# A change to a kernel

A Trainium2 kernel in raw Bass. Each change is traced through the code before it is run; then its result is given, and at the end why.

## The inputs

The reference program's inputs, by name, type and shape:

~~~text
x: float32 [16, 128, 512]
ctx_2048: float32 [16, 128, 512]
L0_xattn_w: float32 [512]
L0_xattn_u: float32 [512]
L0_ffn_gate_w: float32 [8, 512]
L0_ffn_expert_gate_w: float32 [8, 256, 512]
L0_ffn_expert_up_w: float32 [8, 256, 512]
L0_ffn_expert_down_w: float32 [8, 512, 256]
L0_ffn_shared_gate_w: float32 [1024, 512]
L0_ffn_shared_up_w: float32 [1024, 512]
L0_ffn_shared_down_w: float32 [512, 1024]
L0_ffn_shared_expert_gate_w: float32 [1, 512]
~~~

## The kernel

This version passes the check below. Parts that the changes do not touch are left out, as marked.

~~~python
from contextlib import ExitStack
import concourse.bass as bass
from concourse import mybir
F32, F16, I32, U32 = mybir.dt.float32, mybir.dt.float16, mybir.dt.int32, mybir.dt.uint32
ALU, ACT, AX = mybir.AluOpType, mybir.ActivationFunctionType, mybir.AxisListType
ds = bass.ds
P = 128
B, T, H = 16, 128, 512
E, IE, IS, TOPK = 8, 256, 1024, 2
HC = H // P
IC = IE // P
SU = IS // IE
NSLOT = (TOPK * B * T + E * (P - 1)) // P
GUW, DW = HC * 2 * IE, IC * H
UW = GUW + DW
LAG = 3
NX = LAG + 1
NB = 6
SPLIT0 = 1
XS = 1024.0
EPS = 1e-5
RN = E + 1
SHARED, ROUTER = E, E + 1
S_GU, S_D, TANH, KAPPA, YINV = range(5)
HI_LO = [(0, 0), (0, 1), (1, 0)]
WKV0 = E * UW
SH0 = WKV0 + 4 * 2 * H
N_EXP = SU * B
GATHERS = 4
PADS = B * T
TOP_STEPS, GATE_STEPS, NORM_STEPS, SCALE_STEPS = 5, 1, 4, 10
CONSTS, WKVC = 17, 6
RT_EXP, RT_MASK = 2, 5
def wait_from(eng, sem, value):
    if not (isinstance(value, int) and value <= 0):
        eng.wait_ge(sem, value)
def span(ap, start, n):
    return ap[:, start:start + n] if isinstance(start, int) else ap[:, ds(start, n)]
def rows(dram, t):
    return dram[t * P:(t + 1) * P, :] if isinstance(t, int) else dram[ds(t * P, P), :]
def turns(eng, turn):
    for i in range(SPLIT0):
        turn(i)
    turn(SPLIT0, shared_split=0)
    turn(SPLIT0 + 1, shared_split=2)
    turn(LAG, j=0, se=0)
    turn(LAG + 1, j=1, se=1, he=0)
    with eng.Fori(LAG + 2, LAG + E - 1) as i:
        turn(i, j=i - LAG, se=i - LAG, he=i - (LAG + 1), le=i - (LAG + 2))
    turn(LAG + E - 1, j=E - 1, he=E - 2, le=E - 3)
    turn(LAG + E, j=E, le=E - 2)
    with eng.Fori(LAG + E + 1, B - 1) as i:
        turn(i, j=i - LAG)
    turn(B - 1, j=B - 1 - LAG)
class Link:
    def __init__(self, eng, sem):
        self.eng, self.sem, self.n = eng, sem, 0
    def __call__(self, ins):
        self.n += 1
        ins.then_inc(self.sem, 1)
        self.eng.wait_ge(self.sem, self.n)
def build(nc, x, ctx_t, wu, wr, wgu, wd, out):
    ctx = ExitStack()
    with ctx:
        def sb(name, shape, dt=F32):
            return ctx.enter_context(nc.sbuf_tensor(name, shape, dt))
        def bank(name):
            return ctx.enter_context(nc.psum_tensor(name, [P, 512], F32))
        def sems(names):
            return [ctx.enter_context(nc.semaphore(n)) for n in names.split()]
        xn_dram = nc.dram_tensor("xn_rows", (B * T + P, H), F32).ap()
        ids_dram = nc.dram_tensor("slots", (NSLOT * P, 2), I32).ap()
# ... lines 73 to 95 left out
        eidi, idsi, wsl = sb("eidi", [P, NSLOT], I32), sb("idsi", [P, NSLOT], I32), sb("wsl", [P, NSLOT])
        idx = [sb(f"idx{i}", [P, 1], I32) for i in range(GATHERS)]
        adx = [sb(f"adx{i}", [P, 1], I32) for i in range(2)]
        iota8, iotaj, restart = sb("iota8", [P, E]), sb("iotaj", [P, NSLOT]), sb("restart", [P, E * B])
        gy = sb("gy", [P, 2])
        def taken(n, at=[0]):
            at[0] += n
            return cb[:, at[0] - n:at[0]]
# ... lines 104 to 110 left out
        late = [(B - NB + k) % NB for k in range(NB)]
        xg = [xb[:, k * H:(k + 1) * H] for k in late[0:GATHERS]]
        ye = [xb[:, k * H:(k + 1) * H] for k in late[GATHERS:]]
        xe = [kb[:, :].bitcast(F16), xnb[:, :].bitcast(F16)]
        KT, YT, XT, LG = bank("KT"), bank("YT"), bank("XT"), bank("LG")
        GU = [bank("GU0"), bank("GU1")]
        HT, DN = bank("HT"), bank("DN")
# ... lines 118 to 120 left out
        consts, tables, tables_act = sems("consts tables tables_act")
        stat1, agg1, norm1, k_rdy, k_t, kp1, exps, v1, v2 = sems(
            "stat1 agg1 norm1 k_rdy k_t kp1 exps v1 v2")
        scans, nd, rcp, ymul, y_rdy, y_t, x1_rdy, stat2, agg2, norm2 = sems(
            "scans nd rcp ymul y_rdy y_t x1_rdy stat2 agg2 norm2")
# ... lines 126 to 135 left out
        def wkv(t, r, n=1):
            if isinstance(t, int):
                return wall[:, WKV0 + ((t % 2) * 4 + r) * H:WKV0 + ((t % 2) * 4 + r + n) * H]
            return wall[:, ds((t % 2) * (4 * H) + (WKV0 + r * H), n * H)]
        def wkv_chunk(t, r, c):
            off = WKV0 + r * H + c * T
            if isinstance(t, int):
                return wall[:, (t % 2) * 4 * H + off:(t % 2) * 4 * H + off + T]
            return wall[:, ds((t % 2) * (4 * H) + off, T)]
        def part(buf, t):
            return buf[:, (t % 2) * H:(t % 2 + 1) * H] if isinstance(t, int) else buf[:, ds((t % 2) * H, H)]
        def xrow(t):
            return span(xb, (t % NB) * H, H)
        def xt_row(t, lo):
            return span(xt, (t % NX) * (2 * H) + lo * H, H)
        def split(base, off, n):
            return wall16[:, 2 * base + off:2 * base + off + n] if isinstance(base, int) \
                else wall16[:, ds(base * 2 + off, n)]
        def gate_up(base, lo, c, n=1):
            return split(base, lo * GUW + c * 2 * IE, n * 2 * IE)
        def down(base, lo, c, n=1):
            return split(base, 2 * GUW + lo * DW + c * H, n * H)
        def scale(row, k):
            return span(scl, row * 5 + k, 1)
        def sh_base(s):
            return SH0 + s * UW
        def plain(eng):
            eng.sem_inc(waited, 1)
        block = ctx.enter_context(nc.Block())
        @block.sync
        def _(sp):
# ... lines 167 to 175 left out
            def store_xn(t):
                sp.wait_ge(xn_rdy, t + 1)
                plain(sp)
                sp.dma_start(rows(xn_dram, t), xnb[:]).then_inc(xn_st, 16)
            def store_sum(j):
                sp.wait_ge(dn_free, j + 1)
                plain(sp)
                wait_from(sp, out_st, j * 16)
                plain(sp)
                sp.dma_start(rows(out, j), xrow(j)).then_inc(out_st, 16)
            def load_expert(e):
# ... lines 187 to 189 left out
                sp.wait_ge(w_lo, SU)
                src = (wgu[e], wd[e]) if isinstance(e, int) else tuple(
                    w[ds(e, 1), :, :].rearrange("a p n -> (a p) n") for w in (wgu, wd))
                sp.dma_start(span(wall, base, GUW), src[0]).then_inc(e_ld, 16)
# ... lines 194 to 206 left out
            sp.dma_start(out[PADS:PADS + P, :], yb[:]).then_inc(ids_zst, 16)
            def turn(i, j=None, se=None, he=None, le=None, shared_split=None):
                is_first, is_last = isinstance(i, int) and i == 0, isinstance(i, int) and i == B - 1
                if not is_first and not is_last:
                    load(i + 1)
                if se is not None:
                    load_expert(se)
                if not is_first:
                    store_xn(i - 1)
                if j is not None and not (isinstance(j, int) and j == 0):
                    store_sum(j - 1)
            turns(sp, turn)
            store_xn(B - 1)
            sp.wait_ge(y_rdy, B)
            load_expert(E - 1)
            for j in range(B - LAG - 1, B - 1):
                store_sum(j)
            sp.wait_ge(scattered, TOPK * B * 16)
# ... lines 225 to 230 left out
        def _(pool):
# ... lines 232 to 254 left out
            assert link.n == CONSTS
            def norm(t, k, stats_rdy, steps, used):
                pool.wait_ge(stats_rdy, t + 1)
                wait_from(pool, used, t)
                plain(pool)
                nc.gpsimd.tensor_scalar(nrm[:, k, 0:1], mv[:, k, 1:2], EPS, None, ALU.add).then_inc(steps, 1)
                nc.gpsimd.tensor_scalar(nrm[:, k, 1:2], mv[:, k, 0:1], -1.0, None, ALU.mult).then_inc(steps, 1)
                pool.wait_ge(steps, t * NORM_STEPS + 2)
                nc.gpsimd.tensor_tensor(nrm[:, k, 2:3], nrm[:, k, 0:1], mhalf[:], ALU.pow).then_inc(steps, 1)
                pool.wait_ge(steps, t * NORM_STEPS + 3)
                nc.gpsimd.tensor_tensor(nrm[:, k, 3:4], nrm[:, k, 1:2], nrm[:, k, 2:3], ALU.mult).then_inc(steps, 1)
            def second_product(t):
                pool.wait_ge(exps, t + 1)
                nc.gpsimd.tensor_tensor(wkv(t, 3), wkv(t, 2), part(cb, t), ALU.mult).then_inc(v2, 1)
            def expert_lo(e, k):
                raw = (e + 1) * UW + k * (GUW // 2)
                hi, lo = (gate_up(e * UW, q, 0, HC) if k < 2 else down(e * UW, q, 0, IC) for q in range(2))
                if k == 0:
                    pool.wait_ge(w_ws, e * 3 + 3)
                if k < 2:
                    half = GUW // 2
                    hi, lo = split(e * UW, k * half, half), split(e * UW, GUW + k * half, half)
                ins = nc.gpsimd.tensor_tensor(lo, span(wall, raw, GUW // 2), hi, ALU.subtract)
                if k == 2:
                    ins.then_inc(w_lo, 1)
            def scales(k, row):
                base = 0 if isinstance(k, int) and k == 0 else k * SCALE_STEPS + 1
                TS, n = nc.gpsimd.tensor_scalar, 0
                def step(ins, wait=True):
                    nonlocal n
                    n += 1
                    ins.then_inc(scale_step, 1)
                    if wait:
                        pool.wait_ge(scale_step, base + n)
                        plain(pool)
                pool.wait_ge(exponents, k * 3 + 3)
                plain(pool)
                field = [scf[:, 4 + f:5 + f] for f in range(5)]
                e_gu, e_d, h_gu, h_d, tmp = (scf[:, c:c + 1] for c in (0, 1, 2, 3, 9))
                step(TS(scf[:, 0:4], sci[:, 0:4], 1.0, None, ALU.mult))
                step(TS(scf[:, 4:6], scf[:, 2:4], -1.0, 205.0, ALU.mult, ALU.add), False)
                step(TS(field[TANH], h_gu, 38.0, None, ALU.add), False)
                step(TS(tmp, h_gu, 2.0, 83.0, ALU.mult, ALU.add), False)
                step(TS(field[YINV], e_gu, -84.0, None, ALU.add))
                step(nc.gpsimd.tensor_tensor(field[KAPPA], tmp, e_gu, ALU.subtract), False)
                step(nc.gpsimd.tensor_tensor(field[YINV], field[YINV], h_d, ALU.add))
                step(TS(field[YINV], field[YINV], 0.0, 254.0, ALU.max, ALU.min))
                step(TS(sci[:, 4:9], scf[:, 4:9], float(1 << 23), None, ALU.mult))
                step(pool.tensor_copy(span(scl, row * 5, 5).bitcast(I32), sci[:, 4:9]))
                assert n == SCALE_STEPS
            norm(0, 0, agg1, norm1, k_rdy)
            scales(0, ROUTER)
            nc.gpsimd.tensor_scalar(scale(ROUTER, YINV), scale(ROUTER, TANH), 2.0, None,
                                    ALU.mult).then_inc(scale_step, 1)
            def turn(i, j=None, se=None, he=None, le=None, shared_split=None):
                if le is not None:
                    expert_lo(le, 0)
                if not (isinstance(i, int) and i == 0):
                    norm(i - 1, 1, agg2, norm2, xn_rdy)
                second_product(i)
                if le is not None:
                    expert_lo(le, 1)
                    expert_lo(le, 2)
                if se is not None:
                    scales(se + 2, se)
                if not (isinstance(i, int) and i == B - 1):
                    norm(i + 1, 0, agg1, norm1, k_rdy)
                if shared_split == 0:
                    scales(1, SHARED)
            turns(pool, turn)
            norm(B - 1, 1, agg2, norm2, xn_rdy)
            scales(E + 1, E - 1)
            pool.wait_ge(ids_zst, 48)
            pool.wait_ge(rt_pos, 1)
            for t in range(B):
                for k in range(TOPK):
                    pool.indirect_dma_start(ids_dram, bass.IndirectOffsetOnAxis(ap=posi[:, k, t:t + 1], axis=0),
                                            pairs[:, k, t, :], None).then_inc(scattered, 16)
            for k in range(3):
                expert_lo(E - 1, k)
            pool.wait_ge(ids_rdy, 2)
            pool.wait_ge(xn_st, 16 * B)
            pool.wait_ge(out_st, 16 * (B - 2))
            def gather_tile(j, r):
                if not isinstance(j, int):
                    pool.wait_ge(gather[r], (j - r) // GATHERS * 16)
                elif j >= GATHERS:
                    pool.wait_ge(gather[r], j // GATHERS * 16)
                pool.tensor_copy(idx[r][:], span(idsi, j, 1)).then_inc(idx_rdy, 1)
                wait_from(pool, g_t, j - GATHERS + 1)
                plain(pool)
                pool.wait_ge(idx_rdy, j + 1)
                plain(pool)
                pool.indirect_dma_start(xg[r], None, xn_dram, bass.IndirectOffsetOnAxis(ap=idx[r][:, 0:1], axis=0)
                                        ).then_inc(gather[r], 16)
            def add_rows(j, r):
                wait_from(pool, added, j * 16)
                plain(pool)
                pool.tensor_copy(adx[r][:], span(idsi, j, 1)).then_inc(adx_rdy, 1)
                pool.wait_ge(dn_free, j + (B + 1))
                plain(pool)
                pool.wait_ge(adx_rdy, j + 1)
                plain(pool)
                pool.indirect_dma_start(out, bass.IndirectOffsetOnAxis(ap=adx[r][:, 0:1], axis=0), ye[r], None,
                                        compute_op=ALU.add).then_inc(added, 16)
            for j in range(GATHERS - 1):
                gather_tile(j, j)
            gather_tile(GATHERS - 1, GATHERS - 1)
            pool.wait_ge(out_st, 16 * B)
            add_rows(0, 0)
            with pool.Fori(1, (NSLOT - GATHERS) // GATHERS + 1) as m:
                for r in range(GATHERS):
                    gather_tile(m * GATHERS + r, r)
                    add_rows(m * GATHERS + (r - (GATHERS - 1)), (r + 1) % 2)
            for j in range(NSLOT // GATHERS * GATHERS, NSLOT):
                gather_tile(j, j % GATHERS)
                add_rows(j - (GATHERS - 1), (j + 1) % 2)
            for j in range(NSLOT - (GATHERS - 1), NSLOT):
                add_rows(j, j % 2)
        @block.scalar
        def _(act):
            def square(src, junk, n, out1):
                nc.scalar.activation(junk, src, ACT.Square, accum_out=out1).then_inc(sq, 1)
            act.wait_ge(consts, CONSTS)
            nc.scalar.activation(warm[:], mhalf[:], ACT.Tanh).then_inc(tables_act, 1)
            act.wait_ge(tables, WKVC)
            nc.scalar.activation(wkvc[:, 6, :], wkvc[:, 5, :], ACT.Exp).then_inc(tables_act, 1)
            act.wait_ge(small_ld, 32)
            square(wr_raw[:], junk[:, 0:HC * RN], HC * RN, ssqe[:, 0:1])
            def first_norm(t):
                act.wait_ge(norm1, (t + 1) * NORM_STEPS)
                wait_from(act, k_t, t)
                plain(act)
                nc.scalar.activation(kb[:], xrow(t), ACT.Identity, bias=nrm[:, 0, 3:4],
                                     scale=nrm[:, 0, 2:3]).then_inc(k_rdy, 1)
            def second_norm(t):
                act.wait_ge(norm2, (t + 1) * NORM_STEPS)
                wait_from(act, xn_t, t)
                wait_from(act, xn_st, 16 * t)
                if isinstance(t, int) and t == 0:
                    act.wait_ge(ids_zst, 48)
                plain(act)
                nc.scalar.activation(xnb[:], xrow(t), ACT.Identity, bias=nrm[:, 1, 3:4],
                                     scale=nrm[:, 1, 2:3]).then_inc(xn_rdy, 1)
            def both_exps(t):
                act.wait_ge(kp1, t + 1)
                wait_from(act, ymul, t - 1)
                plain(act)
                for c in range(HC):
                    nc.scalar.activation(wkv_chunk(t, 2, c), wkv_chunk(t, 1, c), ACT.Exp, bias=wkvc[:, 4, c:c + 1])
                nc.scalar.activation(wkv(t, 0), wkv(t, 1), ACT.Exp).then_inc(exps, 1)
            def act_hi(t):
                act.wait_ge(xn_t, t + 1)
                if not isinstance(t, int) or t >= NX:
                    act.wait_ge(gu, (t - NX + 1) * SU)
                plain(act)
                nc.scalar.activation(xt_row(t, 0), XT[:], ACT.Copy, scale=XS).then_inc(x_hi, 1)
            def router_out(t):
                act.wait_ge(logits, t + 1)
                wait_from(act, top, t * TOP_STEPS)
                nc.scalar.activation(lgt[:], LG[:, 0:RN], ACT.Copy, scale=scale(ROUTER, YINV)).then_inc(lg_rdy, 1)
                act.wait_ge(lg_rdy, t + 1)
                wait_from(act, gated, t * GATE_STEPS)
                nc.scalar.activation(sg[:], lgt[:, E:E + 1], ACT.Tanh, scale=0.5).then_inc(gate_tanh, 1)
            def unit_tanh(n, par, row):
                act.wait_ge(gu, n + 1)
                wait_from(act, h_rdy, n - 1)
                plain(act)
                nc.scalar.activation(th[par][:], GU[par][:, 0:IE], ACT.Tanh, scale=scale(row, TANH)).then_inc(tanh, 1)
            def unit_hi(n, par):
                act.wait_ge(h_t, n + 1)
                wait_from(act, dn, n - 1)
                nc.scalar.activation(hx[par][:, 0:IE], HT[:, 0:IE], ACT.Copy).then_inc(h_hi, 1)
            def shared_square(s):
                act.wait_ge(sh_ld[s], 32)
                wait_from(act, sq_sum, 1)
                raw = (4 + s) * UW
                square(span(wall, raw, GUW), span(wall, s * UW, GUW), GUW, ssq[:, s:s + 1])
                square(span(wall, raw + GUW, DW), span(wall, s * UW + GUW, DW), DW, ssq[:, SU + s:SU + s + 1])
            def shared_hi(s):
                raw = (4 + s) * UW
                act.wait_ge(scale_step, 2 * SCALE_STEPS + 1)
                nc.scalar.activation(gate_up(sh_base(s), 0, 0, HC), span(wall, raw, GUW), ACT.Copy,
                                     scale=scale(SHARED, S_GU)).then_inc(w_hi, 1)
                nc.scalar.activation(down(sh_base(s), 0, 0, IC), span(wall, raw + GUW, DW), ACT.Copy,
                                     scale=scale(SHARED, S_D)).then_inc(w_hi, 1)
# ... lines 441 to 449 left out
            def expert_piece(e, k):
                half = GUW // 2
                raw = span(wall, (e + 1) * UW + k % 3 * half, half)
                if k == 0:
                    act.wait_ge(scale_step, e * SCALE_STEPS + (3 * SCALE_STEPS + 1))
                    plain(act)
                    act.wait_ge(w_lo, e + SU)
                    plain(act)
                if k < 3:
                    hi = split(e * UW, k * half, half) if k < 2 else down(e * UW, 0, 0, IC)
                    nc.scalar.activation(hi, raw, ACT.Copy, scale=scale(e, S_GU if k < 2 else S_D)).then_inc(w_hi, 1)
                else:
                    act.wait_ge(w_hi, e * 3 + (2 * SU + 2 + k - 3))
                    plain(act)
                    nc.scalar.activation(raw, raw, ACT.Copy, scale=scale(e, S_GU if k < 5 else S_D)).then_inc(w_ws, 1)
            first_norm(0)
            act.wait_ge(scale_step, SCALE_STEPS + 1)
            nc.scalar.activation(wr_hl[:, 0, :], wr_raw[:], ACT.Copy, scale=scale(ROUTER, S_GU)).then_inc(w_hi, 1)
            def turn(i, j=None, se=None, he=None, le=None, shared_split=None):
                is_first, is_last = isinstance(i, int) and i == 0, isinstance(i, int) and i == B - 1
                n = None if j is None else j * SU
                def square_(k):
                    if se is not None:
                        expert_square(se, k)
                def piece(k):
                    if he is not None:
                        expert_piece(he, k)
                if n is not None and not (isinstance(j, int) and j == 0):
                    unit_hi(n - 1, 1)
                both_exps(i)
                if n is not None:
                    unit_tanh(n, 0, SHARED)
                square_(0)
                if not is_first:
                    second_norm(i - 1)
                square_(1)
                if n is not None:
                    unit_hi(n, 0)
                    square_(2)
                    unit_tanh(n + 1, 1, SHARED)
                piece(0)
                if not is_first:
                    act_hi(i - 1)
                if n is not None:
                    unit_hi(n + 1, 1)
                    piece(1)
                    unit_tanh(n + 2, 0, SHARED)
                    piece(2)
                    unit_hi(n + 2, 0)
                piece(3)
                if not is_first:
                    router_out(i - 1)
                piece(4)
                if n is not None:
                    unit_tanh(n + 3, 1, SHARED)
                if not is_last:
                    first_norm(i + 1)
                piece(5)
                if is_first:
                    shared_square(0)
                    shared_square(1)
                if shared_split is not None:
                    if shared_split == 0:
                        shared_square(2)
                        shared_square(3)
                    shared_hi(shared_split)
                    shared_hi(shared_split + 1)
            turns(act, turn)
            def shared_tile(j, beside=lambda u: None):
                n = SU * j
                unit_hi(n - 1, 1)
                for u in range(SU):
                    unit_tanh(n + u, u % 2, SHARED)
                    beside(u)
                    if u < SU - 1:
                        unit_hi(n + u, u % 2)
            def last_of_mix(u):
                if u == 0:
                    second_norm(B - 1)
                if u == 1:
                    act_hi(B - 1)
                if u == 2:
                    router_out(B - 1)
                    for k in range(3):
                        expert_square(E - 1, k)
                if u == 3:
                    expert_piece(E - 1, 0)
                    expert_piece(E - 1, 1)
            shared_tile(B - LAG, last_of_mix)
            act.wait_ge(rt, RT_EXP)
            nc.scalar.activation(r_d, r_d, ACT.Exp).then_inc(rt_exp, 1)
            nc.scalar.activation(r_m, r_m, ACT.Exp).then_inc(rt_exp, 1)
            shared_tile(B - LAG + 1, lambda u: expert_piece(E - 1, 2 + u))
            for j in range(B - LAG + 2, B):
                shared_tile(j)
            def gathered_hi(j, r):
                act.wait_ge(g_t, j + 1)
                wait_from(act, gu, N_EXP + j - 1)
                nc.scalar.activation(xe[r][:, 0:H], XT[:], ACT.Copy, scale=XS).then_inc(g_hi, 1)
            def expert_unit(j, r, ahead=True):
                e = act.value_load(span(eidi[0:1, :], j, 1), min_val=0, max_val=E - 1)
                unit_hi(N_EXP + j - 1, (N_EXP + 1 + r) % 2)
                if ahead:
                    gathered_hi(j + 1, 1 - r)
                unit_tanh(N_EXP + j, (N_EXP + r) % 2, e)
            act.wait_ge(rt_pos, 2)
            gathered_hi(0, 0)
            expert_unit(0, 0)
            with act.Fori(0, (NSLOT - 3) // 2) as m:
                expert_unit(m * 2 + 1, 1)
                expert_unit(m * 2 + 2, 0)
            expert_unit(NSLOT - 2, 1)
            expert_unit(NSLOT - 1, 0, ahead=False)
            unit_hi(N_EXP + NSLOT - 1, 0)
        @block.tensor
        def _(pe):
            def transposes(dst, src, n, done):
                for c in range(n):
                    ins = nc.tensor.transpose(dst[:, c * P:(c + 1) * P], src[:, c * P:(c + 1) * P], ident[:])
                ins.then_inc(done, 1)
            def keys_t(t):
                pe.wait_ge(k_rdy, t + 1)
                wait_from(pe, kp1, t)
                transposes(KT, kb, HC, k_t)
            def y_back(t):
                pe.wait_ge(y_rdy, t + 1)
                wait_from(pe, x1_rdy, t)
                transposes(YT, yb, HC, y_t)
            def xn_t_(t):
                pe.wait_ge(xn_rdy, t + 1)
                wait_from(pe, x_lo, t)
                transposes(XT, xnb, HC, xn_t)
            def router(t, sums_before=None):
                pe.wait_ge(x_lo, t + 1)
                if isinstance(t, int) and t == 0:
                    pe.wait_ge(wr_lo, 1)
                wait_from(pe, lg_rdy, t)
                if sums_before is not None:
                    pe.wait_ge(sq_red, sums_before)
                for m in range(3 * HC):
                    c, (xp, wp) = m // 3, HI_LO[m % 3]
                    ins = nc.tensor.matmul(LG[:, 0:RN], span(xt, (t % NX) * (2 * H) + (xp * H + c * P), P),
                                           wr_hl[:, wp, c * RN:(c + 1) * RN], start=m == 0, stop=m == 3 * HC - 1)
                ins.then_inc(logits, 1)
            def sum_squares(k, squares, routed):
                pe.wait_ge(sq, squares)
                wait_from(pe, lg_rdy, routed)
                if isinstance(k, int) and k == 1:
                    nc.tensor.matmul(LG[:, 0:2 * SU], ones[:], ssq[:], start=True, stop=True).then_inc(sq_sum, 1)
                    return
                nc.tensor.matmul(LG[:, 0:2], ones[:], ssqe[:, 0:2], start=True, stop=False)
                nc.tensor.matmul(LG[:, 0:2], ones[:], ssqe[:, 2:4], start=False, stop=True).then_inc(sq_sum, 1)
            def products(par, lhs, base, first, last):
                for m in range(first, last):
                    c, (xp, wp) = m // 3, HI_LO[m % 3]
                    ins = nc.tensor.matmul(GU[par][:], lhs(xp, c), gate_up(base, wp, c), start=m == 0,
                                           stop=m == 3 * HC - 1)
                return ins
            def hidden_t(n, par):
                pe.wait_ge(h_rdy, n + 1)
                wait_from(pe, h_lo, n)
                transposes(HT, hb[par], IC, h_t)
            def down_products(n, par, base, start, stop, sums):
                pe.wait_ge(h_lo, n + 1)
                if start:
                    wait_from(pe, dn_free, sums)
                for m in range(3 * IC):
                    c, (hp, wp) = m // 3, HI_LO[m % 3]
                    ins = nc.tensor.matmul(DN[:], hx[par][:, hp * IE + c * P:hp * IE + (c + 1) * P],
                                           down(base, wp, c), start=start and m == 0, stop=stop and m == 3 * IC - 1)
                ins.then_inc(dn, 1)
            def unit(n, par, lhs, base, before, between=None):
                wait_from(pe, h_rdy, n - 1)
                products(par, lhs, base, 0, 6)
                if before is not None:
                    down_products(n - 2, par, *before)
                if not (isinstance(n, int) and n == 0):
                    hidden_t(n - 1, 1 - par)
                if between is not None:
                    between()
                products(par, lhs, base, 6, 3 * HC).then_inc(gu, 1)
            def shared_down(j, u):
                return sh_base(u), u == 0, u == SU - 1, j
            def shared_units(j, beside=lambda u: None):
                lhs = lambda xp, c: span(xt, (j % NX) * (2 * H) + (xp * H + c * P), P)
                for u in range(SU):
                    if isinstance(j, int) and j == 0:
                        pe.wait_ge(w_lo, u + 1)
                    if u >= 2:
                        before = shared_down(j, u - 2)
                    else:
                        before = None if isinstance(j, int) and j == 0 else shared_down(j - 1, SU - 2 + u)
                    unit(SU * j + u, u % 2, lhs, sh_base(u), before)
                    beside(u)
            pe.wait_ge(consts, CONSTS)
            sum_squares(0, 1, 0)
            keys_t(0)
            def turn(i, j=None, se=None, he=None, le=None, shared_split=None):
                is_first, is_last = isinstance(i, int) and i == 0, isinstance(i, int) and i == B - 1
                if j is None:
                    if not is_first:
                        xn_t_(i - 1)
                        router(i - 1, {1: 1, SPLIT0 + 1: 2}.get(i))
                    keys_t(i + 1)
                    y_back(i)
                    if shared_split == 0:
                        sum_squares(1, 2 * SU + 1, i)
                else:
                    def beside(u):
                        if u == 1:
                            xn_t_(i - 1)
                            if se is not None:
                                sum_squares(se + 2, se * 3 + (2 * SU + 4), i - 1)
                        if u == 2:
                            router(i - 1, None if se is None else se + 3)
                    shared_units(j, beside)
                    if not is_last:
                        keys_t(i + 1)
                    y_back(i)
            turns(pe, turn)
            def last_of_mix(u):
                if u == 1:
                    xn_t_(B - 1)
                if u == 2:
                    router(B - 1)
                    sum_squares(1 + E, 2 * SU + 1 + 3 * E, B)
            shared_units(B - LAG, last_of_mix)
            def route_sums(u):
                if u > 0:
                    return
                pe.wait_ge(rt, RT_MASK)
                pe.wait_ge(sq_red, E + 2)
                nc.tensor.matmul(KT[:, 0:B * E], tri[:], r_mask, start=True, stop=True)
                nc.tensor.matmul(LG[:, 0:B * E], ones[:], r_mask, start=True, stop=True).then_inc(rt_sums, 1)
            shared_units(B - LAG + 1, route_sums)
            for j in range(B - LAG + 2, B):
                shared_units(j)
            pe.wait_ge(ids_f, 2)
            nc.tensor.transpose(KT[:, 0:NSLOT], ids_float, ident[0:NSLOT, 0:NSLOT])
            nc.tensor.transpose(KT[:, NSLOT:2 * NSLOT], ids_weight, ident[0:NSLOT, 0:NSLOT]).then_inc(ids_t, 1)
            def gathered_t(j, r):
                pe.wait_ge(gather[r], 16 * (j // GATHERS + 1) if isinstance(j, int)
                           else ((j - r) // GATHERS) * 16 + 16)
                wait_from(pe, g_lo, j)
                transposes(XT, xg[r], HC, g_t)
            def expert_of(j):
                return pe.value_load(span(eidi[0:1, :], j, 1), min_val=0, max_val=E - 1) * UW
            def expert_unit(j, r, ahead=True):
                base = expert_of(j)
                if isinstance(j, int) and j < 2:
                    before = shared_down(B - 1, SU - 2 + j)
                else:
                    before = (expert_of(j - 2), True, True, j + (B - 2))
                pe.wait_ge(g_lo, j + 1)
                unit(N_EXP + j, r % 2, lambda xp, c: xe[r % 2][:, xp * H + c * P:xp * H + (c + 1) * P], base, before,
                     (lambda: gathered_t(j + 1, (r + 1) % GATHERS)) if ahead else None)
            pe.wait_ge(w_lo, SU + E)
            pe.wait_ge(rt_pos, 2)
            gathered_t(0, 0)
            for j in range(GATHERS):
                expert_unit(j, j)
            with pe.Fori(1, (NSLOT - GATHERS) // GATHERS + 1) as m:
                for r in range(GATHERS):
                    expert_unit(m * GATHERS + r, r)
            for j in range(NSLOT // GATHERS * GATHERS, NSLOT):
                expert_unit(j, j % GATHERS, ahead=j < NSLOT - 1)
            n = N_EXP + NSLOT
            down_products(n - 2, n % 2, expert_of(NSLOT - 2), True, True, B + NSLOT - 2)
# ... lines 718 to 720 left out
        def _(dve):
            TT, STT = nc.vector.tensor_tensor, nc.vector.scalar_tensor_tensor
            def grid(ap):
                return ap.rearrange("p (c t) -> p c t", t=T)
            def keys(t):
                dve.wait_ge(k_t, t + 1)
                wait_from(dve, ymul, t - 1)
                TT(wkv(t, 1), KT[:], growth[:], ALU.subtract).then_inc(kp1, 1)
            def scan_e(t):
                dve.wait_ge(x_ld, t * 32 + 32)
                dve.wait_ge(exps, t + 1)
                TT(wkv(t, 1), wkv(t, 0), part(cb, t), ALU.mult).then_inc(v1, 1)
                dve.wait_ge(v1, t + 1)
                nc.vector.tensor_tensor_scan(wkv(t, 0), decay[:], wkv(t, 0), 0.0, ALU.mult, ALU.add).then_inc(scans, 1)
            def scan_ev(t):
                nc.vector.tensor_tensor_scan(wkv(t, 1), decay[:], wkv(t, 1), 0.0, ALU.mult, ALU.add).then_inc(scans, 1)
            def add_now(t):
                dve.wait_ge(scans, t * 2 + 2)
                dve.wait_ge(v2, t + 1)
                now, before = grid(wkv(t, 2, 2))[:, :, 1:T], grid(wkv(t, 0, 2))[:, :, 0:T - 1]
                TT(now, now, before, ALU.add).then_inc(nd, 1)
            def reciprocals(t, first):
                if first == 0:
                    dve.wait_ge(nd, t + 1)
                for c in range(first, first + 2):
                    a = wkv_chunk(t, 2, c)
                    nc.vector.reciprocal(a, a).then_inc(rcp, 1)
            def quotient(t):
                dve.wait_ge(rcp, t * HC + HC)
                wait_from(dve, y_t, t)
                if isinstance(t, int) and t == 0:
                    dve.wait_ge(ids_zst, 48)
                TT(yb[:], wkv(t, 3), wkv(t, 2), ALU.mult).then_inc(ymul, 1)
                dve.wait_ge(ymul, t + 1)
                nc.vector.tensor_scalar(grid(yb[:])[:, :, 0:1], grid(part(cb, t))[:, :, 0:1], 1.0, None,
                                        ALU.mult).then_inc(y_rdy, 1)
            def stats(t, k, stat, agg, used):
# ... lines 758 to 762 left out
                nc.vector.bn_aggr(mv[:, k, :], st6[:, k, :]).then_inc(agg, 1)
            def stats1(t):
                dve.wait_ge(x_ld, t * 32 + 32)
                stats(t, 0, stat1, agg1, norm1)
            def residual(t):
                dve.wait_ge(y_t, t + 1)
                TT(xrow(t), YT[:], xrow(t), ALU.add).then_inc(x1_rdy, 1)
                dve.wait_ge(x1_rdy, t + 1)
                stats(t, 1, stat2, agg2, norm2)
            def act_lo(t):
                dve.wait_ge(x_hi, t + 1)
                STT(xt_row(t, 1), XT[:], XS, xt_row(t, 0), ALU.mult, ALU.subtract).then_inc(x_lo, 1)
            def top2_gate(t):
                dve.wait_ge(lg_rdy, t + 1)
                plain(dve)
                nc.vector.max(mx8[:], lgt[:, 0:E]).then_inc(top, 1)
                dve.wait_ge(top, t * TOP_STEPS + 1)
                plain(dve)
                nc.vector.max_index(ix8[:], mx8[:], lgt[:, 0:E]).then_inc(top, 1)
                dve.wait_ge(gate_tanh, t + 1)
                nc.vector.tensor_scalar(span(gate, t, 1), sg[:], 0.5, 0.5, ALU.mult, ALU.add).then_inc(gated, 1)
                nc.vector.tensor_scalar(span(lga, t * E, E), lgt[:, 0:E], 1.0, None, ALU.mult).then_inc(top, 1)
                nc.vector.tensor_scalar(span(mxa, t * TOPK, TOPK), mx8[:, 0:TOPK], 1.0, None,
                                        ALU.mult).then_inc(top, 1)
                dve.wait_ge(top, t * TOP_STEPS + 2)
                nc.vector.tensor_scalar(span(ixa, t * TOPK, TOPK), ix8[:, 0:TOPK], 1.0, None,
                                        ALU.mult).then_inc(top, 1)
            def read_sums(k):
                if not isinstance(k, int) or k > 0:
                    dve.wait_ge(scale_step, k * SCALE_STEPS + 1)
                    plain(dve)
                dve.wait_ge(sq_sum, k + 1)
                plain(dve)
                if isinstance(k, int) and k == 1:
                    ins = nc.vector.tensor_reduce(scw[:], LG[:, 0:2 * SU].rearrange("p (a s) -> p a s", s=SU),
                                                  AX.X, ALU.max)
                else:
                    ins = nc.vector.tensor_copy(scw[:], LG[:, 0:2])
                ins.then_inc(sq_red, 1)
                dve.wait_ge(sq_red, k + 1)
                TS = nc.vector.tensor_scalar
                TS(sci[:, 0:2], scw[:].bitcast(I32), 23, None, ALU.logical_shift_right).then_inc(exponents, 1)
                dve.wait_ge(exponents, k * 3 + 1)
                TS(sci[:, 2:4], sci[:, 0:2], 1, None, ALU.add).then_inc(exponents, 1)
                dve.wait_ge(exponents, k * 3 + 2)
                TS(sci[:, 2:4], sci[:, 2:4], 1, None, ALU.logical_shift_right).then_inc(exponents, 1)
# ... lines 809 to 815 left out
            def hidden(n, par, row):
                dve.wait_ge(tanh, n + 1)
                STT(th[par][:], th[par][:], 1.0, GU[par][:, 0:IE], ALU.add, ALU.mult).then_inc(a1, 1)
                dve.wait_ge(a1, n + 1)
                wait_from(dve, h_t, n - 1)
                STT(hb[par][:], th[par][:], scale(row, KAPPA), GU[par][:, IE:2 * IE], ALU.mult,
                    ALU.mult).then_inc(h_rdy, 1)
            def hidden_lo(n, par):
                dve.wait_ge(h_hi, n + 1)
                TT(hx[par][:, IE:2 * IE], HT[:, 0:IE], hx[par][:, 0:IE], ALU.subtract).then_inc(h_lo, 1)
            def accumulate(j):
                dve.wait_ge(gated, j * GATE_STEPS + GATE_STEPS)
                dve.wait_ge(scale_step, 2 * SCALE_STEPS + 1)
                TT(gy[:, 0:1], span(gate, j, 1), scale(SHARED, YINV), ALU.mult).then_inc(gyr, 1)
                dve.wait_ge(dn, j * SU + SU)
                dve.wait_ge(gyr, j + 1)
                STT(xrow(j), DN[:], gy[:, 0:1], xrow(j), ALU.mult, ALU.add).then_inc(dn_free, 1)
            dve.wait_ge(consts, CONSTS)
            stats1(0)
            dve.wait_ge(small_ld, 32)
            link = Link(dve, tables)
            w, u = wu_sb[:, 0:HC], wu_sb[:, HC:2 * HC]
            k_ = [wkvc[:, r, :] for r in range(8)]
            link(nc.vector.tensor_scalar(k_[0], w, 0.0, None, ALU.max))
            link(nc.vector.tensor_scalar(k_[1], k_[0], -1.0, None, ALU.mult))
            link(TT(k_[2], u, k_[1], ALU.max))
            link(TT(k_[3], k_[1], k_[2], ALU.subtract))
            link(TT(k_[4], u, k_[0], ALU.add))
            link(nc.vector.tensor_scalar(k_[5], w, 0.0, None, ALU.min))
            assert link.n == WKVC
            dve.wait_ge(tables_act, 2)
            for c in range(HC):
                link(nc.vector.tensor_scalar(growth[:, c * T:(c + 1) * T], decay[:, c * T:(c + 1) * T],
                                             k_[0][:, c:c + 1], k_[3][:, c:c + 1], ALU.mult, ALU.subtract))
            for c in range(HC):
                link(nc.vector.tensor_scalar(decay[:, c * T:(c + 1) * T], decay[:, c * T:(c + 1) * T],
                                             0.0, k_[6][:, c:c + 1], ALU.is_gt, ALU.mult))
            read_sums(0)
            dve.wait_ge(w_hi, 1)
            STT(wr_hl[:, 1, :], wr_raw[:], scale(ROUTER, S_GU), wr_hl[:, 0, :], ALU.mult,
                ALU.subtract).then_inc(wr_lo, 1)
            def turn(i, j=None, se=None, he=None, le=None, shared_split=None):
                is_first, is_last = isinstance(i, int) and i == 0, isinstance(i, int) and i == B - 1
                n = None if j is None else j * SU
                later = n is not None and not (isinstance(j, int) and j == 0)
                keys(i)
                if later:
                    hidden_lo(n - 1, 1)
                if not is_first:
                    residual(i - 1)
                if n is not None:
                    hidden(n, 0, SHARED)
                scan_e(i)
                if n is not None:
                    hidden_lo(n, 0)
                scan_ev(i)
                if n is not None:
                    hidden(n + 1, 1, SHARED)
                if later:
                    accumulate(j - 1)
                add_now(i)
                if n is not None:
                    hidden_lo(n + 1, 1)
                if se is not None:
                    read_sums(se + 2)
                reciprocals(i, 0)
                if not is_first:
                    act_lo(i - 1)
                if n is not None:
                    hidden(n + 2, 0, SHARED)
                reciprocals(i, 2)
                if n is not None:
                    hidden_lo(n + 2, 0)
                if not is_last:
                    stats1(i + 1)
                quotient(i)
                if n is not None:
                    hidden(n + 3, 1, SHARED)
                if not is_first:
                    top2_gate(i - 1)
                if shared_split is not None:
                    if shared_split == 0:
                        read_sums(1)
                    shared_lo(shared_split)
                    shared_lo(shared_split + 1)
            turns(dve, turn)
            def shared_tile(j, beside=lambda u: None):
                n = SU * j
                hidden_lo(n - 1, 1)
                for u in range(SU):
                    hidden(n + u, u % 2, SHARED)
                    if u == 1:
                        accumulate(j - 1)
                    beside(u)
                    if u < SU - 1:
                        hidden_lo(n + u, u % 2)
            def last_of_mix(u):
                if u == 0:
                    residual(B - 1)
                if u == 1:
                    act_lo(B - 1)
                if u == 2:
                    top2_gate(B - 1)
                    read_sums(E + 1)
            shared_tile(B - LAG, last_of_mix)
            step = Link(dve, rt)
            def te(ap):
                return ap.rearrange("p (t e) -> p t e", t=B)
            def et(ap):
                return ap.rearrange("p (e t) -> p e t", e=E)
            def choice(k, buf):
                return buf[:, :].rearrange("p (t k) -> p t k", k=TOPK)[:, :, k:k + 1]
            def route_choices():
                dve.wait_ge(top, TOP_STEPS * B)
                step(TT(te(r_d), te(lga[:]), choice(0, mxa).to_broadcast([P, B, E]), ALU.subtract))
                step(TT(r_m.rearrange("p (t k) -> p t k", k=TOPK), mxa[:, :].rearrange("p (t k) -> p t k", k=TOPK),
                        choice(0, mxa).to_broadcast([P, B, TOPK]), ALU.subtract))
                assert step.n == RT_EXP
                for k, one in enumerate((r_one0, r_one1)):
                    step(TT(te(one), iota8[:].unsqueeze(1).to_broadcast([P, B, E]),
                            choice(k, ixa).to_broadcast([P, B, E]), ALU.is_equal))
                step(TT(r_mask, r_one0, r_one1, ALU.add))
                assert step.n == RT_MASK
                dve.wait_ge(rt_exp, 2)
                step(nc.vector.tensor_reduce(r_sum, te(r_d), AX.X, ALU.add))
                step(nc.vector.reciprocal(r_inv, r_sum))
                for k in range(TOPK):
                    step(TT(pairs[:, k, :, 1:2].bitcast(F32), choice(k, r_m), r_inv.unsqueeze(2), ALU.mult))
            def route_slots():
                dve.wait_ge(rt_sums, 1)
                step(nc.vector.tensor_copy(et(r_tot), LG[:, 0:B * E].rearrange("p (t e) -> p e t", t=B)))
                step(nc.vector.tensor_tensor_scan(r_incl, restart[:], r_tot, 0.0, ALU.mult, ALU.add))
                step(TT(r_tot, r_incl, r_tot, ALU.subtract))
                count = et(r_incl)[:, :, B - 1:B]
                step(nc.vector.tensor_scalar(r_cnt.unsqueeze(2), count, float(P - 1), None, ALU.add))
                step(nc.vector.tensor_scalar(r_cnt, r_cnt, P.bit_length() - 1, None, ALU.logical_shift_right))
                step(nc.vector.tensor_copy(r_tiles, r_cnt))
                step(nc.vector.tensor_tensor_scan(r_end, ones[:, 0:E], r_tiles, 0.0, ALU.mult, ALU.add))
                step(TT(r_off, r_end, r_tiles, ALU.subtract))
                step(STT(et(r_tot), r_off.unsqueeze(2).to_broadcast([P, E, B]), float(P), et(r_tot),
# ... lines 956 to 966 left out
            route_choices()
            shared_tile(B - LAG + 1, lambda u: route_slots() if u == 0 else None)
            for j in range(B - LAG + 2, B):
                shared_tile(j)
            dve.wait_ge(ids_ld, 16)
# ... lines 972 to 976 left out
            def gathered_lo(j, r):
                dve.wait_ge(g_hi, j + 1)
                STT(xe[r][:, H:2 * H], XT[:], XS, xe[r][:, 0:H], ALU.mult, ALU.subtract).then_inc(g_lo, 1)
            def expert_rows(j, r):
                e = dve.value_load(span(eidi[0:1, :], j, 1), min_val=0, max_val=E - 1)
                if isinstance(j, int) and j < 2:
                    dve.wait_ge(out_st, 16 * B)
                else:
                    dve.wait_ge(added, j * 16 - 16)
                dve.wait_ge(dn, j + (N_EXP + 1))
                nc.vector.tensor_scalar(ye[r], DN[:], scale(e, YINV), span(wsl, j, 1), ALU.mult,
                                        ALU.mult).then_inc(dn_free, 1)
            def expert_unit(j, r, ahead=True):
                e = dve.value_load(span(eidi[0:1, :], j, 1), min_val=0, max_val=E - 1)
                hidden_lo(N_EXP + j - 1, 1 - r)
                if ahead:
                    gathered_lo(j + 1, 1 - r)
                if isinstance(j, int) and j == 1:
                    accumulate(B - 1)
                if not (isinstance(j, int) and j < 2):
                    expert_rows(j - 2, r)
                hidden(N_EXP + j, r, e)
            dve.wait_ge(rt_pos, 2)
            gathered_lo(0, 0)
            for j in range(4):
                expert_unit(j, j % 2)
            with dve.Fori(2, NSLOT // 2) as m:
                expert_unit(m * 2, 0)
                expert_unit(m * 2 + 1, 1)
# ... lines 1006 to 1009 left out
def kernel(**inputs):
    import numpy as np
    from concourse import bacc
    from concourse.bass_utils import run_bass_kernel_spmd
    def halves(gate, up):
        both = np.stack([gate.reshape(-1, IE, HC, P), up.reshape(-1, IE, HC, P)], axis=1)
        return both.transpose(0, 4, 3, 1, 2).reshape(-1, P, GUW)
    def downs(w):
        return w.reshape(-1, H, IC, P).transpose(0, 3, 2, 1).reshape(-1, P, DW)
# ... lines 1019 to 1033 left out
    aps = {n: nc.dram_tensor(n, v.shape, F32, kind="ExternalInput").ap() for n, v in arrays.items()}
    out = nc.dram_tensor("out", (B * T + P, H), F32, kind="ExternalOutput").ap()
# ... lines 1036 to 1039 left out
~~~

## The check

Each version is built for the chip and then run in the instruction-level simulator with its race detector on. The run must end, and the outputs must be finite and agree with the reference within bounds. A version can fail by a data race, a semaphore race, a deadlock, NaN or inf, wrong values, a read of memory that it has not written, or a refusal by the build. The simulator fills memory that was never written with NaN and refuses most reads of bytes that still belong to an earlier tile.

## Change 1, to the kernel above

~~~diff
--- before.py
+++ after.py
@@ -315,10 +315,10 @@
                 if le is not None:
                     expert_lo(le, 1)
                     expert_lo(le, 2)
+                if not (isinstance(i, int) and i == B - 1):
+                    norm(i + 1, 0, agg1, norm1, k_rdy)
                 if se is not None:
                     scales(se + 2, se)
-                if not (isinstance(i, int) and i == B - 1):
-                    norm(i + 1, 0, agg1, norm1, k_rdy)
                 if shared_split == 0:
                     scales(1, SHARED)
             turns(pool, turn)
@@ -357,19 +357,20 @@
                 plain(pool)
                 pool.indirect_dma_start(out, bass.IndirectOffsetOnAxis(ap=adx[r][:, 0:1], axis=0), ye[r], None,
                                         compute_op=ALU.add).then_inc(added, 16)
-            for j in range(GATHERS - 1):
-                gather_tile(j, j)
-            gather_tile(GATHERS - 1, GATHERS - 1)
+            for j in range(GATHERS + 1):
+                gather_tile(j, j % GATHERS)
             pool.wait_ge(out_st, 16 * B)
-            add_rows(0, 0)
-            with pool.Fori(1, (NSLOT - GATHERS) // GATHERS + 1) as m:
+            for j in range(GATHERS + 1, 2 * GATHERS):
+                gather_tile(j, j % GATHERS)
+                add_rows(j - (GATHERS + 1), (j + 1) % 2)
+            with pool.Fori(2, (NSLOT - GATHERS) // GATHERS + 1) as m:
                 for r in range(GATHERS):
                     gather_tile(m * GATHERS + r, r)
-                    add_rows(m * GATHERS + (r - (GATHERS - 1)), (r + 1) % 2)
+                    add_rows(m * GATHERS + (r - (GATHERS + 1)), (r + 1) % 2)
             for j in range(NSLOT // GATHERS * GATHERS, NSLOT):
                 gather_tile(j, j % GATHERS)
-                add_rows(j - (GATHERS - 1), (j + 1) % 2)
-            for j in range(NSLOT - (GATHERS - 1), NSLOT):
+                add_rows(j - (GATHERS + 1), (j + 1) % 2)
+            for j in range(NSLOT - (GATHERS + 1), NSLOT):
                 add_rows(j, j % 2)
         @block.scalar
         def _(act):
@@ -487,24 +488,24 @@
                     unit_hi(n, 0)
                     square_(2)
                     unit_tanh(n + 1, 1, SHARED)
-                piece(0)
+                if not (isinstance(i, int) and i < 2):
+                    router_out(i - 2)
                 if not is_first:
                     act_hi(i - 1)
                 if n is not None:
                     unit_hi(n + 1, 1)
-                    piece(1)
+                piece(0)
+                if not is_last:
+                    first_norm(i + 1)
+                piece(1)
+                if n is not None:
                     unit_tanh(n + 2, 0, SHARED)
                     piece(2)
                     unit_hi(n + 2, 0)
-                piece(3)
-                if not is_first:
-                    router_out(i - 1)
-                piece(4)
-                if n is not None:
+                    piece(3)
+                    piece(4)
                     unit_tanh(n + 3, 1, SHARED)
-                if not is_last:
-                    first_norm(i + 1)
-                piece(5)
+                    piece(5)
                 if is_first:
                     shared_square(0)
                     shared_square(1)
@@ -527,6 +528,7 @@
                 if u == 0:
                     second_norm(B - 1)
                 if u == 1:
+                    router_out(B - 2)
                     act_hi(B - 1)
                 if u == 2:
                     router_out(B - 1)
@@ -649,25 +651,28 @@
                 if j is None:
                     if not is_first:
                         xn_t_(i - 1)
-                        router(i - 1, {1: 1, SPLIT0 + 1: 2}.get(i))
+                    if i >= 2:
+                        router(i - 2, 2)
                     keys_t(i + 1)
                     y_back(i)
                     if shared_split == 0:
-                        sum_squares(1, 2 * SU + 1, i)
+                        sum_squares(1, 2 * SU + 1, 0)
                 else:
                     def beside(u):
+                        if u == 0:
+                            router(i - 2, E + 1 if se is None else i - 1)
                         if u == 1:
                             xn_t_(i - 1)
-                            if se is not None:
-                                sum_squares(se + 2, se * 3 + (2 * SU + 4), i - 1)
-                        if u == 2:
-                            router(i - 1, None if se is None else se + 3)
+                        if u == 2 and se is not None:
+                            sum_squares(se + 2, se * 3 + (2 * SU + 4), i - 1)
                     shared_units(j, beside)
                     if not is_last:
                         keys_t(i + 1)
                     y_back(i)
             turns(pe, turn)
             def last_of_mix(u):
+                if u == 0:
+                    router(B - 2, E + 1)
                 if u == 1:
                     xn_t_(B - 1)
                 if u == 2:
@@ -873,26 +878,25 @@
                     hidden(n + 1, 1, SHARED)
                 if later:
                     accumulate(j - 1)
+                if not (isinstance(i, int) and i < 2):
+                    top2_gate(i - 2)
                 add_now(i)
                 if n is not None:
                     hidden_lo(n + 1, 1)
-                if se is not None:
-                    read_sums(se + 2)
+                if not is_last:
+                    stats1(i + 1)
                 reciprocals(i, 0)
                 if not is_first:
                     act_lo(i - 1)
                 if n is not None:
                     hidden(n + 2, 0, SHARED)
                 reciprocals(i, 2)
+                quotient(i)
+                if se is not None:
+                    read_sums(se + 2)
                 if n is not None:
                     hidden_lo(n + 2, 0)
-                if not is_last:
-                    stats1(i + 1)
-                quotient(i)
-                if n is not None:
                     hidden(n + 3, 1, SHARED)
-                if not is_first:
-                    top2_gate(i - 1)
                 if shared_split is not None:
                     if shared_split == 0:
                         read_sums(1)
@@ -913,6 +917,7 @@
                 if u == 0:
                     residual(B - 1)
                 if u == 1:
+                    top2_gate(B - 2)
                     act_lo(B - 1)
                 if u == 2:
                     top2_gate(B - 1)
~~~

### Trace

**1. Hunks in order.**
- Pool `turn`: `norm(i + 1, 0, ...)` now precedes `scales(se + 2, se)`. Touches nrm, mv, scf, sci, and norm1, scale_step, exponents.
- Pool gather phase: the lead of gathers over adds grows from 3 to 5. Touches idx, adx, xg, ye, and gather[], g_t, added, out_st.
- Act `turn`: `router_out(i - 2)` moves before act_hi; piece(0) and `first_norm(i + 1)` move; pieces 3 to 5 sit around the last tanh. Touches lgt, sg, kb, wall.
- Act tail: `router_out(B - 2)` at u == 1.
- PE: router lags by two turns, at u == 0; sum_squares moves to u == 2. Bank LG, and sq_red, lg_rdy, logits.
- DVE: `top2_gate(i - 2)`, stats1, quotient and read_sums move; the tail gains `top2_gate(B - 2)`.

**2. Coverage of router indices.** Turns run 0, 1, 2, 3, 4, loop 5..9, 10, 11, loop 12..14, 15. PE turn 2 runs router(0, 2), turn 3 router(1), and turn 15 router(13). The tail gives 14 at u == 0 and 15 at u == 2. Act and DVE guard with `i < 2`, so turns 2..15 give 0..13, then 14 and 15. Each index occurs once on all three engines, in order, so logits, lg_rdy, top and gated keep their counts.

**3. LG at start-up.** sum_squares(0) writes LG and read_sums(0) reads it. Previously router(0) waited sq_red 1 before `sum_squares(1, ...)`. Now sum_squares(1) waits only `sq` >= 9, since `wait_from(pe, lg_rdy, 0)` emits nothing. Can it overwrite LG during the copy to scw? The squares that bring sq to 9 are issued by Act in turns 0 and 1, after Act's `act.wait_ge(scale_step, SCALE_STEPS + 1)`. That 11 comes after scales(0), which waits exponents 3, and the first exponents instruction follows `dve.wait_ge(sq_red, k + 1)`. So sq 9 implies the LG read completed. Ordered.

**4. LG in the steady state.** Turn 3: router(1) waits sq_red `i - 1` = 2, the count of read_sums(1). Turn 5: se = 2, router(3) waits 4, the count of read_sums(3) from turn 4. Turn 10: E + 1 = 9, the count of read_sums(8) from turn 9. Before a sum, `sum_squares(se + 2, ..., i - 1)` waits lg_rdy i-1, which router_out(i-2) supplies. Its sq count at se = 0 is 12 = 9 + 3. Tail: router(15) waits lg_rdy 15, the last sum waits 16, and route_sums still waits sq_red 10. Neither accumulation group opens inside the other, and no reader shares the bank with a write.

**5. xt slots (NX = 4).** act_hi(i-1) overwrites the slot of tile i-5 and waits gu >= (i-4)*4. Router(i-5) ran in PE turn i-3; those gu counts come in turn i-2. The Trainium skill's TensorE page states that MATMULs complete in program order, so gu covers router's reads. For act_hi(4): gu 4 is in turn 3, router(0) in turn 2. Does shared_units(j) still see both halves of xt? Router(j) waited x_lo j+1 in the preceding turn (router(0) in turn 2 for j = 0; router(14) before tile 14). It does.

**6. Deadlock walk, turn i with n = 4j.** Can the new early waits form a cycle?
- DVE keys(i), hidden_lo(n-1), residual(i-1), hidden(n) use keys_t(i), y_back(i-1) and unit n.
- PE router(i-2) after unit n needs x_lo i-1, lg_rdy i-2, sq_red i-1, all from earlier turns.
- Act reaches `router_out(i - 2)` after unit_tanh(n+1); top (i-2)*5 is from the previous turn.
- DVE accumulate(j-1) precedes top2_gate(i-2), so `dn_free` for PE's start in unit n+2 does not depend on the gate. It needs gated j, supplied by top2_gate(i-4).
- act_hi(i-1) needs xn_t_(i-1) at u == 1; unit_hi(n+1) needs hidden_t in unit n+2; both are reachable.
- DVE then does add_now, hidden_lo(n+1), stats1(i+1). Pool's norm(i+1) waits agg1 i+2 after expert_lo pieces. Act's piece(0) needs w_lo from `expert_lo(le, 2)`, before that norm, and first_norm(i+1) follows. DVE's hidden(n+2) waits for a tanh behind first_norm, but stats1(i+1) is already issued before it.
- read_sums(se+2) waits sq_sum from u == 2, after unit n+2, whose hidden_t(n+1) is satisfied. DVE's later hidden_lo(n+2) is needed only in unit n+4's down products and the next transpose, so sum_squares does not wait on it.
- PE unit n+3 needs hidden(n+2), before read_sums. keys_t(i+1) needs k_rdy i+2; y_back(i) needs quotient(i). All were issued.

No cycle.

**7. Buffers of the moved norm.** first_norm(i+1) overwrites kb after k_t i+1, that is keys_t(i). Pool's nrm reuse waits k_rdy i+1. load(i+1)'s own waits are left out; its slot's previous row i-5 is accumulated in DVE turn i-1, so nothing printed makes the earlier stats1 circular. The `stats` wait is partly left out; its call still passes norm1.

**8. Pieces and scales.** piece(0) for e = i-4 waits scale_step 10e+31, reached by scales(e+2) in Pool turn i-1. Pieces 3 to 5 wait w_hi 3e+10 to 3e+12, from pieces 0 to 2 earlier on Act. Every turn with he has n. expert_lo(le, 0) waits w_ws 3le+3 from the previous turn. For scales, exponents come after DVE's stats1(i+1), matching Pool's new order. Turn 1: stats1(2), then read_sums(1); Pool: norm(2), then scales(1). Consistent.

**9. Gather coverage.** NSLOT = (4096 + 1016)//128 = 39. Gathers: 0..4, 5..7, loop m = 2..8 gives 8..35, tail 36..38. Adds: 0..2, 3..30, 31..33, then 34..38. Parity of j-5 equals (j+1)%2, so ye and adx match DVE's buffer choice.

**10. Gather hazards.** gather_tile(4) waits gather[0] 16 for idx[0], then g_t 1 for xg[0]. PE's gathered_t(0) needs w_lo and rt_pos, both already reachable before Pool's new point. xg slots are 4, 5, 0, 1, covered by stores of rows 10..13 under `out_st, 16 * (B - 2)`; ye uses 2 and 3, and DVE waits out_st 16*B. Gather 4 reads xn_dram, so moving it before the final out_st wait does not touch out. Adds keep `wait_from(pool, added, j * 16)`, so they remain serial; behind the final out_st wait they still start after all stores.

**11. Gather/add deadlock.** gather_tile(j) needs gathered_t(j-4), in PE unit j-5. That unit's down start needs expert_rows(j-8), which waits added (j-9)*16: adds up to j-10. Pool has issued up to j-6. Then add_rows(j-5) needs expert_rows(j-5) in DVE unit j-3, requiring gather j-2 and add j-7, both issued. For the final store before add 0, accumulate(15) in DVE unit 1 needs gather 2. At j = 38 the same inequalities hold, and the ending adds need no further gather.

**12. Tail.** DVE at u == 1 does accumulate(12), top2_gate(14), act_lo(15). Act does router_out(14) then act_hi(15), and PE ran router(14) at u == 0. The lgt and sg reuse waits top 75 and gated 15 for router_out(15). Closed.

**13. Weighing.** No new operand type or allocation appears; the extra register expressions are ordinary offsets. The riskiest new access is sum_squares(1) writing LG without a direct sq_red wait, closed by Act's `act.wait_ge(scale_step, SCALE_STEPS + 1)` ahead of the squares. Second is the five-deep gather lead, closed by the g_t and added inequalities. The forecast is a pass, with residual risk in the unprinted waits of stats, load and expert_square.

Verdict before the run: it passes the check (chance of passing: 87 in 100).

### Result

The version passed the check.

## Why change 1 passed

A near version deadlocked:

~~~text
DeadlockException: Deadlock detected!
simulate(): machine quiescent with 18 timeline(s) still parked — deadlock:
  Core 0: DVE waits for ACT, ACT waits for PL, PL waits for DVE.
  The program has branches, so an instruction said to be still to come may never run.
  Core 0: DVE is stuck at I-6228 (TensorTensor, kernel.py:830): h_hi (Sem146) is 9 and must be >= 10. ACT I-1673 (Activation, kernel.py:428) adds 1 on each pass of its loop, and ACT is stuck in that loop at I-1837; 37 more instructions would add to it.
  Core 0: ACT is stuck at I-1837 (EventSemaphore, just before kernel.py:461): w_lo (Sem157) is 4 and must be >= 5. PL I-734 (TensorTen
~~~

From that version to this one:

~~~diff
--- before.py
+++ after.py
@@ -313,9 +313,9 @@
                     norm(i - 1, 1, agg2, norm2, xn_rdy)
                 second_product(i)
-                if not (isinstance(i, int) and i == B - 1):
-                    norm(i + 1, 0, agg1, norm1, k_rdy)
                 if le is not None:
                     expert_lo(le, 1)
                     expert_lo(le, 2)
+                if not (isinstance(i, int) and i == B - 1):
+                    norm(i + 1, 0, agg1, norm1, k_rdy)
                 if se is not None:
                     scales(se + 2, se)
@@ -491,12 +491,12 @@
                 if not (isinstance(i, int) and i < 2):
                     router_out(i - 2)
-                piece(0)
                 if not is_first:
                     act_hi(i - 1)
                 if n is not None:
                     unit_hi(n + 1, 1)
-                piece(1)
+                piece(0)
                 if not is_last:
                     first_norm(i + 1)
+                piece(1)
                 if n is not None:
                     unit_tanh(n + 2, 0, SHARED)
@@ -661,5 +661,5 @@
                     def beside(u):
                         if u == 0:
-                            router(i - 2, E + 1 if isinstance(i, int) and i > LAG + E else i - 1)
+                            router(i - 2, E + 1 if se is None else i - 1)
                         if u == 1:
                             xn_t_(i - 1)
~~~

The tightest place is turn 5 (`he` 1, `le` 0, n = 8).

In the near version DVE stood at `hidden_lo(9)`, needing `h_hi` 10 from Act's `unit_hi(9, 1)`. Act stood before that, in `piece(0)`, needing `w_lo` 5. Only Pool's `expert_lo(0, 2)` supplies it, and Pool had `norm(6, ...)` first. Its wait, likely `agg1` 7 (the Pool entry is cut off), needs `stats1(6)`, which DVE issues after `hidden_lo(9)`.

This version breaks the ring twice. Pool issues `expert_lo(le, 2)` before `norm(i + 1, ...)`, and Act issues `unit_hi(n + 1, 1)` before `piece(0)`. By the code, either order alone opens this ring; neither alone was run. The kernel before the change had `piece(0)` before `unit_hi(n + 1, 1)`, protected by Pool's order.

The third hunk removes a later fault, not run: in turn 11 the old test `i > LAG + E` is false, so `router(9)` would wait `sq_red` 10. `read_sums(8)` in turn 9 leaves 9, and `read_sums(E + 1)` comes only in the tail. Now `se is None` gives 9.

The rule is from code and message: each engine passes its waits in program order, so no wait may depend on work queued behind it.

On a chip. No chip run of this version is shown, and a pass in the simulator leaves that open.

The trace in hindsight. The forecast was right. Step 6 decided it: it puts `expert_lo(le, 2)` before Pool's norm, which opens the ring of the near run. Its other point, `stats1(i+1)` before `hidden(n+2)`, concerns a different wait and held in the near version too. Step 4 gives the `sq_red` 9 of turn 10, which the third hunk also secures for turn 11. Step 13 ranks the LG write and the gather lead as riskiest and leaves out the `w_lo` ring that step 6 had closed. Step 7 rested partly on the left-out `load` and `stats`, and step 13 says so. The pass settles those doubts for the simulator only.

To carry over. When a normalisation or weight-split step is moved among engine queues, follow each semaphore wait to its producer and check what stands before that producer on its own engine, in the first turn where all optional stages run. Also check waits computed from the turn number in turns where the producing stage has ended.
